# A change to a kernel

A Trainium2 kernel in raw Bass for eight cores. Each change is traced through the code before it is run; then its result is given, and at the end why.

## The inputs

From the reference program:

~~~python
kernel_name = 'mk_macaron_d1_jaxref_1024_c74e7c'
~~~

The reference program's inputs, by name, type and shape, before any split over the cores:

~~~text
L0_attn_x: float32 [8, 4096, 1024]
L0_attn_w: float32 [1024]
L0_attn_u: float32 [1024]
L0_attn_mix_k: float32 [1024]
L0_attn_mix_v: float32 [1024]
L0_attn_mix_r: float32 [1024]
L0_attn_Wk: float32 [1024, 1024]
L0_attn_Wv: float32 [1024, 1024]
L0_attn_Wr: float32 [1024, 1024]
L0_attn_Wo: float32 [1024, 1024]
L0_ffn_w_gate: float32 [4096, 1024]
L0_ffn_w_up: float32 [4096, 1024]
L0_ffn_w_down: float32 [1024, 4096]
~~~

## The kernel

This version passes the check below. Parts that the changes do not touch are left out, as marked.

~~~python
import contextlib
import numpy as np
import concourse.bass as bass
import concourse.mybir as mybir
from concourse.bass_utils import run_bass_kernel_spmd
F32 = mybir.dt.float32
BF16 = mybir.dt.bfloat16
F16 = mybir.dt.float16
F8 = mybir.dt.float8e4
ALU = mybir.AluOpType
ACT = mybir.ActivationFunctionType
AXX = mybir.AxisListType.X
P = 128
NEG = -1.0e30
RMAGIC = 12582912.0
HMAGIC = 1536.0
def _flat(t):
    return int(np.prod(t.shape[1:]))
def ap2(t, off, n, pcnt=P):
    return bass.AP(t, off, [[_flat(t), pcnt], [1, n]])
def ap3(t, off, d1, s1, d2, s2=1, pcnt=P):
    return bass.AP(t, off, [[_flat(t), pcnt], [s1, d1], [s2, d2]])
class Sig:
    def __init__(self, nc, ctx, name, table):
        self.sem = ctx.enter_context(nc.semaphore(name))
# ... lines 26 to 28 left out
    def tick(self, key=None, by=1):
        self.n += by
        if key is not None:
            self.at[key] = self.n
        return self.sem
    def val(self, key):
        return self.at[key] if self.whole else self.at.get(key, 1)
def build_pass(table, T, C, II):
    NCT = C // P
    TT = 512
    NSUB = TT // P
    NT = T // TT
    IW = 512
    NIW = II // IW
    NIC = II // P
    NST = NIW * NSUB
    ND = 8
    NJ = NIC // ND
    NW = 11
    NFIRST = 3
    UB = 4096
    XW = TT + 16
    KD = 4
    NSLOT = NCT + 2
    SLOT_FIRST = {0: 0, 1: 2, 2: 5, 3: 8, 4: 11, 5: 14, 6: 17, 7: 20, 8: 23, 9: 26}
    SLOT_LATER = {4: 0, 5: 5, 6: 10, 7: 15, 8: 20, 9: 24}
    nc = bass.Bass("TRN2", target_bir_lowering=False, dynamic_dma_scratch_size=1024)
    x_in = nc.dram_tensor("x", [T, C], F32, kind="ExternalInput").ap()
    out = nc.dram_tensor("out", [T, C], F32, kind="ExternalOutput").ap()
    wf_in = nc.dram_tensor("Wffn", [24, P, UB], F32, kind="ExternalInput").ap()
    wa_in = nc.dram_tensor("Watt", [16, P, UB // 2], F32, kind="ExternalInput").ap()
    prm_d = nc.dram_tensor("prm", [P, 5 * NCT], F32, kind="ExternalInput").ap()
    scr_f = nc.dram_tensor("scr_f", [24, P, UB], F8, kind="Internal").ap()
    scr_a = nc.dram_tensor("scr_a", [16, P, UB // 2], BF16, kind="Internal").ap()
    scr_x1 = nc.dram_tensor("scr_x1", [T, C], F32, kind="Internal").ap()
    scr_x2 = nc.dram_tensor("scr_x2", [T, C], F32, kind="Internal").ap()
    ctx = contextlib.ExitStack()
    with ctx:
        def sbt(name, shape, dt=F32):
            return ctx.enter_context(nc.sbuf_tensor(name, shape, dt))
        def sig(name):
            return Sig(nc, ctx, name, table)
        dv = sig("dve_done")
        ac = sig("act_done")
# ... lines 73 to 75 left out
        ch_in = [sig(f"chunk_landed{i}") for i in range(8)]
        q8_st = [sig(f"ternary_stored{i}") for i in range(2)]
        at_in = [sig(f"attn_chunk_landed{i}") for i in range(2)]
        at_st = [sig(f"attn_chunk_stored{i}") for i in range(2)]
        w_in = [sig(f"unit_landed{i}") for i in range(NW)]
        x_ld = sig("x_landed")
        x_st = sig("x_stored")
        xqT_in = [sig(f"xqT_landed{i}") for i in range(NSUB)]
        hqT_in = [sig(f"hqT_landed{i}") for i in range(NSUB)]
        xnT_in = [sig(f"xnT_landed{i}") for i in range(NSUB)]
        psA = ctx.enter_context(nc.psum_tensor("psA", [P, 8, 512], F32))
        def psum(bank, n, pcnt=P):
            return ap2(psA, bank * 512, n, pcnt)
# ... lines 89 to 93 left out
        ones = sbt("ones", [P, P])
        mhalf = sbt("mhalf", [P, NSUB])
        red = sbt("red", [P, 24])
        acc = sbt("acc", [P, 3])
        wmean = sbt("wmean", [P, 3])
        winv = sbt("winv", [P, 3])
        wk127 = sbt("wk127", [P, 3])
        magic = sbt("magic", [P, 1])
# ... lines 102 to 107 left out
        amax = sbt("amax", [P, NSUB])
        ainv = sbt("ainv", [P, NSUB])
        qs = sbt("qs", [P, NSUB])
        gsc = [sbt(f"gsc{f}", [P, NSUB]) for f in range(2)]
        usc = [sbt(f"usc{f}", [P, NSUB]) for f in range(2)]
        dsc = [sbt(f"dsc{f}", [P, NSUB]) for f in range(2)]
        hm = sbt("hm", [P, NSUB, NIW // 2 + 1])
        ha = sbt("ha", [P, NSUB])
        wkd = sbt("wkd", [P, 1])
        hs = sbt("hs", [P, NSUB])
        xs = sbt("xs", [P, NSUB, C])
        xqT = sbt("xqT", [P, NCT, TT], F16)
        sctx = contextlib.ExitStack()
        def sb0(name, shape, dt=F32):
            return sctx.enter_context(nc.sbuf_tensor(name, shape, dt))
        atf = [sb0(f"atf{i}", [P, UB // 2]) for i in range(2)]
        atb = [sb0(f"atb{i}", [P, UB // 2], BF16) for i in range(2)]
        sctx.close()
        kvr_sb = [sbt(nm, [P, NCT, TT], F16) for nm in ("k_sb", "v_sb", "sr_sb")]
        k_sb, v_sb, sr_sb = kvr_sb
        sctx = contextlib.ExitStack()
        wch = [sb0(f"wch{i}", [P, UB]) for i in range(8)]
        junk = sb0("junk", [P, UB], F16)
        qf = [sb0(f"qf{i}", [P, UB], F16) for i in range(2)]
        q8 = [sb0(f"q8{i}", [P, UB], F8) for i in range(2)]
        sctx.close()
        sctx = contextlib.ExitStack()
        ring = [sb0(f"ring{i}", [P, UB // 2], BF16) for i in range(NW)]
        ring8 = [r.bitcast(F8) for r in ring]
        hbuf = sb0("hbuf", [P, NSUB, II], F16)
        hqT = sb0("hqT", [P, NIC, TT], F16)
        gate = [sb0(f"gate{i}", [P, IW]) for i in range(4)]
        xnT = sb0("xnT", [P, NCT, XW], BF16)
        lrp = [sb0(f"lrp{i}", [P, NCT, TT], BF16) for i in range(2)]
        rwk = lrp[1]
        wctx = contextlib.ExitStack()
        def sb1(name, shape, dt=F32):
            return wctx.enter_context(nc.sbuf_tensor(name, shape, dt))
        ob = sb1("ob", [P, TT + 1])
        pb = sb1("pb", [P, TT + 1])
        qb = sb1("qb", [P, TT + 1])
# ... lines 149 to 153 left out
        wctx = contextlib.ExitStack()
        cen = [sb1(f"cen{i}", [P, C]) for i in range(NSUB)]
        xq = [sb1(f"xq{i}", [P, C], F16) for i in range(NSUB)]
# ... lines 157 to 159 left out
        units = []
# ... lines 161 to 171 left out
            if r >= 1:
                units += [("dn1", r - 1, k) for k in range(ND)]
        unit_no = {u: n for n, u in enumerate(units)}
        def unit_src(ph, k):
            if ph in ("gu0", "gu1"):
                return scr_f[(k % 2) * 8 + k // 2, :, :]
            if ph in ("dn0", "dn1"):
                return scr_f[16 + k, :, :]
            if ph == "kvr":
                return scr_a[k, :, :]
            return scr_a[12 + k, :, :]
        def x_rows(t, i):
            return bass.AP(t.tensor, i * TT * C, [[C, P], [P * C, NSUB], [1, C]])
        def sync_prog(e):
            e.dma_start(prm[:], prm_d[:, :]).then_inc(prm_in.tick("all", 16), 16)
            e.dma_start(xs[:], x_rows(x_in, 0)).then_inc(x_ld.tick(("lnx", 0), 16), 16)
            def chunk(m):
                e.dma_start(wch[m % 8][:], wf_in[m, :, :]).then_inc(ch_in[m % 8].tick(m, 16), 16)
            for m in range(8):
                chunk(m)
            for m in range(24):
                if m + 8 < 24:
                    e.wait_ge(dv.sem, dv.val(("t1", m)))
                    chunk(m + 8)
                e.wait_ge(dv.sem, dv.val(("tern", m)))
                e.dma_start(scr_f[m, :, :], q8[m % 2][:]).then_inc(q8_st[m % 2].tick(m, 16), 16)
            for i in range(2):
                e.wait_ge(q8_st[i].sem, q8_st[i].n)
            def cast_load(a):
                if a >= 2:
                    e.wait_ge(po.sem, po.val(("cast", a - 2)))
                e.dma_start(atf[a % 2][:], wa_in[a, :, :]).then_inc(at_in[a % 2].tick(a, 16), 16)
            def cast_store(a):
                e.wait_ge(po.sem, po.val(("cast", a)))
                e.dma_start(scr_a[a, :, :], atb[a % 2][:]).then_inc(at_st[a % 2].tick(a, 16), 16)
            def turn_xq(f, t):
                for sub in range(NSUB):
                    e.wait_ge(dv.sem, dv.val(("xq", f, t, sub)))
                    e.dma_start_transpose(ap3(xqT, sub * P, NCT, TT, P), xq[sub][:]
                                          ).then_inc(xqT_in[sub].tick((f, t), 16), 16)
            def turn_xn(t):
                for sub in range(NSUB):
                    e.wait_ge(dv.sem, dv.val(("xn", t, sub)))
                    e.dma_start_transpose(ap3(xnT, 16 + sub * P, NCT, XW, P), xn[sub][:]
                                          ).then_inc(xnT_in[sub].tick(t, 16), 16)
            def turn_hq(f, t, sub):
                e.wait_ge(dv.sem, dv.val(("hq", f, t, sub)))
                e.dma_start_transpose(ap3(hqT, sub * P, NIC, TT, P), ap2(hbuf, sub * II, II)
                                      ).then_inc(hqT_in[sub].tick((f, t), 16), 16)
            def after(ph, t, k):
                if ph in ("gu0", "gu1"):
                    f = int(ph == "gu1")
                    if k == 2 * NIW - 3:
                        turn_hq(f, t, 0)
# ... lines 226 to 231 left out
                    turn_xq(1, t - 1)
                if ph == "wo" and t == NT - 1 and k == 3:
                    turn_xq(1, t)
                if ph == "dn0" and t == 0 and k == ND - 1:
                    turn_xn(0)
                if ph == "gu1" and t + 1 < NT and k == 3:
                    turn_xn(t + 1)
                if ph == "kvr" and t + 1 < NT and k == 11:
                    turn_xq(0, t + 1)
                if ph == "gu0" and t == 0:
                    if k == 0:
                        cast_load(0)
                        cast_load(1)
                    cast_store(k)
                    if k + 2 < 16:
                        cast_load(k + 2)
                if ph == "gu0" and k == 1 and t >= 2:
                    e.wait_ge(dv.sem, dv.val(("dev", 1, t - 2, NSUB - 1)))
                    e.dma_start(x_rows(out, t - 2), xs[:]).then_inc(x_st.tick(("out", t - 2), 16), 16)
                if ph == "gu0" and k == 6 and t >= 1:
                    if t >= 2:
                        e.wait_ge(x_st.sem, x_st.val(("out", t - 2)))
                    else:
                        e.wait_ge(dv.sem, dv.val(("xread", 0, t)))
# ... lines 256 to 260 left out
                    e.wait_ge(dv.sem, dv.val(("xread", 1, t - 1)))
# ... lines 262 to 271 left out
                if ph == "dn1" and t < NT - 1 and k == 1:
                    if t + 2 < NT:
                        e.wait_ge(dv.sem, dv.val(("xread", 0, t + 2)))
# ... lines 275 to 277 left out
                    e.wait_ge(x_st.sem, x_st.val(("x2", t)))
                    e.dma_start(xs[:], x_rows(scr_x2, t)).then_inc(x_ld.tick(("d2", t), 16), 16)
                if ph == "dn1" and t == NT - 2 and k == ND - 1:
                    e.wait_ge(dv.sem, dv.val(("dev", 1, t, NSUB - 1)))
                    e.dma_start(x_rows(out, t), xs[:]).then_inc(x_st.tick(("out", t), 16), 16)
                    e.wait_ge(x_st.sem, x_st.val(("out", t)))
                    e.dma_start(xs[:], x_rows(scr_x1, t + 1)).then_inc(x_ld.tick(("wo", t + 1), 16), 16)
            e.wait_ge(dv.sem, dv.val("prep"))
            turn_xq(0, 0)
            for n, (ph, t, k) in enumerate(units):
                if n >= NW:
                    e.wait_ge(pe.sem, pe.val(("unit", n - NW)))
                    after(*units[n - NW])
                if ph in ("kvr", "wo") and t == 0:
                    a = k + (12 if ph == "wo" else 0)
                    e.wait_ge(at_st[a % 2].sem, at_st[a % 2].val(a))
                dst = ring[n % NW] if ph in ("kvr", "wo") else ring8[n % NW]
                e.dma_start(dst[:], unit_src(ph, k)).then_inc(w_in[n % NW].tick(n, 16), 16)
            for n in range(len(units) - NW, len(units)):
                e.wait_ge(pe.sem, pe.val(("unit", n)))
                after(*units[n])
            e.wait_ge(dv.sem, dv.val(("dev", 1, NT - 1, NSUB - 1)))
            e.dma_start(x_rows(out, NT - 1), xs[:]).then_inc(x_st.tick(("out", NT - 1), 16), 16)
            e.wait_ge(x_st.sem, x_st.val(("out", NT - 1)))
        def gpsimd_prog(e):
            def own():
                e.wait_ge(po.sem, po.n)
            e.memset(mhalf[:], -0.5).then_inc(po.tick(), 1)
            def root(key):
                e.wait_ge(dv.sem, dv.val(("var", key)))
                var = ap3(mv, 1, NSUB, 2, 1)
                e.tensor_scalar(ve[:], var, 1.0e-5, None, ALU.add).then_inc(po.tick(), 1)
                own()
                e.tensor_tensor(ry[:], ve[:], mhalf[:], ALU.pow).then_inc(po.tick(), 1)
                own()
                e.tensor_tensor(rt[:], ry[:], ry[:], ALU.mult).then_inc(po.tick(), 1)
                own()
                e.tensor_tensor(rt[:], rt[:], ve[:], ALU.mult).then_inc(po.tick(), 1)
                own()
                e.tensor_scalar(rt[:], rt[:], -0.5, 1.5, ALU.mult, ALU.add).then_inc(po.tick(), 1)
                own()
                e.tensor_tensor(rstd[:], ry[:], rt[:], ALU.mult).then_inc(po.tick(("rstd", key)), 1)
            root(("q", 0, 0))
            for a in range(16):
                e.wait_ge(at_in[a % 2].sem, at_in[a % 2].val(a))
                if a >= 2:
                    e.wait_ge(at_st[a % 2].sem, at_st[a % 2].val(a - 2))
                e.tensor_copy(atb[a % 2][:], atf[a % 2][:]).then_inc(po.tick(("cast", a)), 1)
            for r in range(NT + 1):
                if r >= 1:
                    root(("q", 1, r - 1))
                if r < NT:
                    root(("n", r))
                if r + 1 < NT:
                    root(("q", 0, r + 1))
        def scalar_prog(e):
            def own():
                e.wait_ge(ac.sem, ac.n)
            e.wait_ge(prm_in.sem, prm_in.val("all"))
            e.activation(wneg[:], ap2(prm, 0, NCT), ACT.Exp).then_inc(ac.tick("wexp"), 1)
            def abs_sum(m):
                e.wait_ge(ch_in[m % 8].sem, ch_in[m % 8].val(m))
                own()
                e.activation(junk[:], wch[m % 8][:], ACT.Abs, accum_out=red[:, m:m + 1]
                             ).then_inc(ac.tick(("abs", m)), 1)
            for nb in range(0, 8, 2):
                abs_sum(nb)
            for m in range(24):
                if m % 8 == 0:
                    e.wait_ge(dv.sem, dv.val(("winv", m // 8)))
                if m % 2:
                    e.wait_ge(dv.sem, dv.val(("abs", m)))
                e.activation(wch[m % 8][:], wch[m % 8][:], ACT.Identity, bias=magic[:],
                             scale=winv[:, m // 8:m // 8 + 1]).then_inc(ac.tick(("scaled", m)), 1)
                if m < 16 and m % 8 in (2, 4, 6):
                    abs_sum(m + 6)
                if m < 16 and m % 8 == 7:
                    abs_sum(m + 7)
            gate_free = [0] * 4
            def wkv_slot(t, i):
                if i < NCT:
                    b = i % 2
                    e.wait_ge(dv.sem, dv.val(("A", t, i)))
                    e.activation(ap2(eb[b], 0, 4 * TT), ap2(eb[b], 0, 4 * TT), ACT.Exp
                                 ).then_inc(ac.tick(("ex", t, i)), 1)
                if 1 <= i <= NCT:
                    b = (i - 1) % 2
                    e.wait_ge(dv.sem, dv.val(("B", t, i - 1)))
                    e.activation(dn[b][:], dn[b][:], ACT.Ln).then_inc(ac.tick(), 1)
                    own()
                    e.activation(dn[b][:], dn[b][:], ACT.Exp, scale=-1.0
                                 ).then_inc(ac.tick(("rec", t, i - 1)), 1)
            def gu(f, t, side=None):
                for n in range(NST):
                    iw, sub = n // NSUB, n % NSUB
                    e.wait_ge(pe.sem, pe.val(("g", f, t, n)))
                    if gate_free[n % 4]:
                        e.wait_ge(dv.sem, gate_free[n % 4])
                    e.activation(gate[n % 4][:], psum(2 * (n % 4), IW), ACT.Silu,
                                 scale=gsc[f][:, sub:sub + 1]).then_inc(ac.tick(("gate", f, t, n)), 1)
                    gate_free[n % 4] = dv.val(("h", f, t, n))
                    if side is not None:
                        side(n)
            for r in range(NT + 1):
                s0 = KD if r >= 2 else 0
                starts = SLOT_LATER if r >= 2 else SLOT_FIRST
                def wkv_side(n):
                    for i in range(s0, NCT + 1):
                        if starts[i + 1] == n:
                            wkv_slot(r - 1, i)
                if r < NT:
                    gu(0, r, wkv_side if r >= 1 else None)
                else:
                    for i in range(s0, NCT + 1):
                        wkv_slot(r - 1, i)
                if r >= 1:
                    gu(1, r - 1)
                if r < NT:
                    for m in range(3):
                        for dch in range(NCT):
                            e.wait_ge(pe.sem, pe.val(("kvr", r, m, dch)))
                            e.activation(ap2(kvr_sb[m], dch * TT, TT), psum((m * NCT + dch) % 8, TT),
                                         ACT.Sigmoid if m == 2 else ACT.Copy
                                         ).then_inc(ac.tick(("kvr", r, m, dch)), 1)
                if 1 <= r < NT:
                    for i in range(KD):
                        wkv_slot(r, i)
        def vector_prog(e):
            def own():
                e.wait_ge(dv.sem, dv.n)
# ... lines 408 to 411 left out
            e.memset(stQ[:], 0.0).then_inc(dv.tick(), 1)
            e.wait_ge(ac.sem, ac.val("wexp"))
            e.tensor_scalar(wneg[:], wneg[:], -1.0, None, ALU.mult).then_inc(dv.tick(), 1)
            def abs_sum(m):
                e.wait_ge(ch_in[m % 8].sem, ch_in[m % 8].val(m))
                e.tensor_reduce(red[:, m:m + 1], wch[m % 8][:], AXX, ALU.add,
                                apply_absolute_value=True).then_inc(dv.tick(("abs", m)), 1)
            for nb in range(1, 8, 2):
                abs_sum(nb)
            for m in range(24):
                oi = m // 8
                if m % 8 == 0:
                    e.wait_ge(ac.sem, ac.val(("abs", m + 6)))
                    own()
                    e.tensor_reduce(acc[:, oi:oi + 1], red[:, m:m + 8], AXX, ALU.add
                                    ).then_inc(dv.tick(("acc", oi)), 1)
                    e.wait_ge(pe.sem, pe.val(("sum", oi)))
                    e.tensor_scalar(wmean[:, oi:oi + 1], psum(oi, 1), 1.0 / (C * II), 1.0e-5,
                                    ALU.mult, ALU.max).then_inc(dv.tick(), 1)
                    own()
                    e.reciprocal(winv[:, oi:oi + 1], wmean[:, oi:oi + 1]
                                 ).then_inc(dv.tick(("winv", oi)), 1)
                    if oi < 2:
                        e.tensor_scalar(wk127[:, oi:oi + 1], wmean[:, oi:oi + 1], 1.0 / 127.0, None,
                                        ALU.mult).then_inc(dv.tick(), 1)
                    else:
                        e.tensor_scalar(wkd[:], wmean[:, 2:3], 0.5, None, ALU.mult).then_inc(dv.tick(), 1)
                b = m % 2
                e.wait_ge(ac.sem, ac.val(("scaled", m)))
                e.tensor_scalar(qf[b][:], wch[m % 8][:], RMAGIC, 1.0, ALU.subtract, ALU.min
                                ).then_inc(dv.tick(("t1", m)), 1)
                own()
                if m >= 2:
                    e.wait_ge(q8_st[b].sem, q8_st[b].val(m - 2))
                e.tensor_scalar(q8[b][:], qf[b][:], -1.0, None, ALU.max, saturate=False
                                ).then_inc(dv.tick(("tern", m)), 1)
                if m < 16 and m % 8 in (3, 5, 7):
                    abs_sum(m + 6)
                if m < 16 and m % 8 == 7:
                    abs_sum(m + 8)
            for i in range(2):
                e.wait_ge(q8_st[i].sem, q8_st[i].n)
            e.memset(hm[:], 0.0).then_inc(dv.tick("prep"), 1)
            own()
            def stats(key):
                for sub in range(NSUB):
                    for j in range(2):
                        e.bn_stats(st6[:, sub, 6 * j:6 * j + 6], ap2(xs, sub * C + 512 * j, 512)
                                   ).then_inc(dv.tick(), 1)
                    yield
                own()
                for sub in range(NSUB):
                    e.bn_aggr(mv[:, sub, :], ap3(st6, sub * 12, 2, 6, 6)
                              ).then_inc(dv.tick(("var", key)), 1)
                yield
            def ln_quant(f, t):
                for _ in stats(("q", f, t)):
                    pass
                own()
                for sub in range(NSUB):
                    e.tensor_scalar(cen[sub][:], ap2(xs, sub * C, C), mv[:, sub, 0:1], None,
                                    ALU.subtract).then_inc(dv.tick(("xread", f, t)), 1)
                own()
                for sub in range(NSUB):
                    e.tensor_reduce(amax[:, sub:sub + 1], cen[sub][:], AXX, ALU.max,
                                    apply_absolute_value=True).then_inc(dv.tick(), 1)
                own()
                e.wait_ge(po.sem, po.val(("rstd", ("q", f, t))))
                e.tensor_tensor(amax[:], amax[:], rstd[:], ALU.mult).then_inc(dv.tick(), 1)
                own()
                e.tensor_scalar(amax[:], amax[:], 1.0e-5, None, ALU.max).then_inc(dv.tick(), 1)
                own()
                e.reciprocal(ainv[:], amax[:]).then_inc(dv.tick(), 1)
                e.tensor_scalar(gsc[f][:], amax[:], wk127[:, 0:1], None, ALU.mult).then_inc(dv.tick(), 1)
                e.tensor_scalar(usc[f][:], amax[:], wk127[:, 1:2], None, ALU.mult).then_inc(dv.tick(), 1)
                own()
                e.scalar_tensor_tensor(qs[:], ainv[:], 127.0, rstd[:], ALU.mult, ALU.mult
                                       ).then_inc(dv.tick(), 1)
                own()
                for sub in range(NSUB):
                    e.tensor_scalar(xq[sub][:], cen[sub][:], qs[:, sub:sub + 1], HMAGIC,
                                    ALU.mult, ALU.add).then_inc(dv.tick(), 1)
                    own()
                    e.tensor_scalar(xq[sub][:], xq[sub][:], HMAGIC, None, ALU.subtract
                                    ).then_inc(dv.tick(("xq", f, t, sub)), 1)
# ... lines 497 to 597 left out
                e.wait_ge(ac.sem, ac.val(("kvr", t, 2, NCT - 1)))
# ... lines 599 to 602 left out
            def wkv_slot(t, i):
                if i == 0:
                    wkv_begin(t)
                if i < NCT:
                    yield from wkv_A(t, i)
                if 1 <= i <= NCT:
                    yield from wkv_B(t, i - 1)
                if i >= 2:
                    yield from wkv_C(t, i - 2)
            def wkv(t, i0, i1):
                for i in range(i0, i1):
                    yield from wkv_slot(t, i)
            def wkv_paced(t, starts, pace):
                step = 0
                for i, at in starts.items():
                    while step < at:
                        yield
                        step += 1
                    k = 0
                    for _ in wkv_slot(t, i):
                        k += 1
                        if k % pace == 0:
                            yield
                            step += 1
# ... lines 627 to 648 left out
                    e.wait_ge(ac.sem, ac.val(("gate", f, t, n)))
# ... lines 650 to 670 left out
            def down_out(f, t):
                for sub in range(NSUB):
                    e.wait_ge(pe.sem, pe.val(("dn", f, t, sub)))
                    e.scalar_tensor_tensor(ap2(xs, sub * C, C), psum(2 * sub, C), dsc[f][:, sub:sub + 1],
                                           ap2(xs, sub * C, C), ALU.mult, ALU.add
                                           ).then_inc(dv.tick(("dev", f, t, sub)), 1)
            e.wait_ge(x_ld.sem, x_ld.val(("lnx", 0)))
            ln_quant(0, 0)
            for r in range(NT + 1):
                s0 = KD if r >= 2 else 0
                if r < NT:
                    gu(0, r, iter(()) if r == 0 else wkv_paced(r - 1, SLOT_FIRST, 3) if r == 1
                       else wkv_paced(r - 1, SLOT_LATER, 2), 1)
                else:
                    for _ in wkv(r - 1, s0, NSLOT):
                        pass
                if r >= 1:
                    e.wait_ge(x_ld.sem, x_ld.val(("wo", r - 1)))
                    for sub in range(NSUB):
                        e.wait_ge(pe.sem, pe.val(("wo", r - 1, sub)))
                        e.tensor_tensor(ap2(xs, sub * C, C), psum(2 * sub, C), ap2(xs, sub * C, C), ALU.add
                                        ).then_inc(dv.tick(("x2", r - 1, sub)), 1)
                    own()
                    ln_quant(1, r - 1)
                if r < NT:
                    if r:
                        e.wait_ge(x_ld.sem, x_ld.val(("d1", r)))
                    down_out(0, r)
                    own()
                if r >= 1:
# ... lines 701 to 705 left out
                    e.wait_ge(pe.sem, pe.val(("kvr", r, 0, NCT - 1)))
# ... lines 707 to 711 left out
                if r >= 1:
                    if r < NT:
                        for _ in wkv(r, 0, KD):
                            pass
                        e.wait_ge(x_ld.sem, x_ld.val(("d2", r - 1)))
                    down_out(1, r - 1)
        def tensor_prog(e):
            e.wait_ge(dv.sem, dv.val("ones"))
            for oi in range(3):
                e.wait_ge(dv.sem, dv.val(("acc", oi)))
                e.matmul(psum(oi, 1), ones[:], acc[:, oi:oi + 1], start=True, stop=True
                         ).then_inc(pe.tick(("sum", oi)), 1)
            dv_out = [0] * 8
            ac_out = [0] * 8
            def bank(b):
                if dv_out[b]:
                    e.wait_ge(dv.sem, dv_out[b])
                if ac_out[b]:
                    e.wait_ge(ac.sem, ac_out[b])
                dv_out[b] = ac_out[b] = 0
                return b
            def landed(u):
                n = unit_no[u]
                e.wait_ge(w_in[n % NW].sem, w_in[n % NW].val(n))
                return n % NW
            def used(u):
                pe.at[("unit", unit_no[u])] = pe.n
            def gu(f, t):
                ph = f"gu{f}"
                for iw in range(NIW):
                    for sub in range(NSUB):
                        n = iw * NSUB + sub
                        b = 2 * (n % 4)
                        if iw == 0:
                            e.wait_ge(xqT_in[sub].sem, xqT_in[sub].val((f, t)))
                        for j, nm_ in ((0, "g"), (1, "u")):
                            s = landed((ph, t, 2 * iw + j)) if sub == 0 else unit_no[(ph, t, 2 * iw + j)] % NW
                            bank(b + j)
                            for ct in range(NCT):
                                mm = e.matmul(psum(b + j, IW), ap2(xqT, ct * TT + sub * P, P),
                                              bass.AP(ring8[s], ct * IW, [[UB, P], [1, IW]]),
                                              start=(ct == 0), stop=(ct == NCT - 1))
                            mm.then_inc(pe.tick((nm_, f, t, n)), 1)
                            if sub == NSUB - 1:
                                used((ph, t, 2 * iw + j))
                        ac_out[b] = ac.val(("gate", f, t, n))
                        dv_out[b + 1] = dv.val(("h", f, t, n))
            def down(f, t):
                ph = f"dn{f}"
                def block(k, sub):
                    s = unit_no[(ph, t, k)] % NW
                    for j in range(NJ):
                        for cw in range(2):
                            mm = e.matmul(psum(2 * sub + cw, 512),
                                          ap2(hqT, (k * NJ + j) * TT + sub * P, P),
                                          bass.AP(ring8[s], j * C + cw * 512, [[UB, P], [1, 512]]),
                                          start=(k == 0 and j == 0), stop=(k == ND - 1 and j == NJ - 1))
                    mm.then_inc(pe.tick(("dn", f, t, sub)), 1)
                    if sub == NSUB - 1:
                        used((ph, t, k))
# ... lines 772 to 842 left out
def kernel(L0_attn_x, L0_attn_w, L0_attn_u, L0_attn_mix_k, L0_attn_mix_v,
# ... lines 844 to 846 left out
    B, T, C = x.shape
    II = int(L0_ffn_w_gate.shape[0])
    def rows_units(w):
        w = np.asarray(w, np.float32).reshape(8, 512, 8, 128)
        return w.transpose(0, 3, 2, 1).reshape(8, 128, 4096)
    def cols_units(w, n):
        w = np.asarray(w, np.float32).reshape(C, n, -1, 128)
        return w.transpose(1, 3, 2, 0).reshape(n, 128, -1)
    def proj_units(w):
        w = np.asarray(w, np.float32).reshape(4, 2, 128, 8, 128)
        return w.transpose(0, 4, 1, 3, 2).reshape(4, 128, 2048)
# ... lines 858 to 875 left out
~~~

## The check

Each version is built for the chip and then run in the instruction-level simulator with its race detector on. The run must end, and the outputs must be finite and agree with the reference within bounds. A version can fail by a data race, a semaphore race, a deadlock, NaN or inf, wrong values, a read of memory that it has not written, or a refusal by the build. The simulator fills memory that was never written with NaN and refuses most reads of bytes that still belong to an earlier tile. The race detector takes semaphore waits and drains, with what follows from them, as order. Queue order serves between TensorE's matmuls and transposes, except in the row-tile case below; on another engine it does not order a compute instruction's write after an earlier compute instruction's read, whatever the distance. It also counts as data races, when nothing orders them, two engines on one PSUM bank and 32-partition quadrant, reads included; two matmuls from different row tiles of one tiling mode into one bank and quadrant; and two Pool instructions in which different Q7 cores both read or both write the same 16 partitions, the cores being counted from each operand's start partition. A wait on an engine's compute instruction covers its earlier compute instructions. Most reads of SBUF or PSUM bytes last written under another tensor's name are refused, padding included.

## Change 1, to the kernel above

~~~diff
--- before.py
+++ after.py
@@ -45,11 +45,13 @@
     ND = 8
     NJ = NIC // ND
     NW = 11
+    NW0 = 5
     NFIRST = 3
     UB = 4096
     XW = TT + 16
     KD = 4
     NSLOT = NCT + 2
+    SUM_BANK = (0, 1, 6)
     SLOT_FIRST = {0: 0, 1: 2, 2: 5, 3: 8, 4: 11, 5: 14, 6: 17, 7: 20, 8: 23, 9: 26}
     SLOT_LATER = {4: 0, 5: 5, 6: 10, 7: 15, 8: 20, 9: 24}
     nc = bass.Bass("TRN2", target_bir_lowering=False, dynamic_dma_scratch_size=1024)
@@ -114,6 +116,7 @@
         hm = sbt("hm", [P, NSUB, NIW // 2 + 1])
         ha = sbt("ha", [P, NSUB])
         wkd = sbt("wkd", [P, 1])
+        prepd = sbt("prepd", [P, 1])
         hs = sbt("hs", [P, NSUB])
         xs = sbt("xs", [P, NSUB, C])
         xqT = sbt("xqT", [P, NCT, TT], F16)
@@ -123,26 +126,34 @@
         atf = [sb0(f"atf{i}", [P, UB // 2]) for i in range(2)]
         atb = [sb0(f"atb{i}", [P, UB // 2], BF16) for i in range(2)]
         sctx.close()
+        sctx = contextlib.ExitStack()
+        atw = sb0("atw", [P, UB])
+        junk = sb0("junk", [P, UB], F16)
+        sctx.close()
         kvr_sb = [sbt(nm, [P, NCT, TT], F16) for nm in ("k_sb", "v_sb", "sr_sb")]
         k_sb, v_sb, sr_sb = kvr_sb
         sctx = contextlib.ExitStack()
-        wch = [sb0(f"wch{i}", [P, UB]) for i in range(8)]
-        junk = sb0("junk", [P, UB], F16)
-        qf = [sb0(f"qf{i}", [P, UB], F16) for i in range(2)]
-        q8 = [sb0(f"q8{i}", [P, UB], F8) for i in range(2)]
-        sctx.close()
-        sctx = contextlib.ExitStack()
-        ring = [sb0(f"ring{i}", [P, UB // 2], BF16) for i in range(NW)]
+        ring = [sb0(f"ring{i}", [P, UB // 2], BF16) for i in range(NW0)]
+        gate = [sb0(f"gate{i}", [P, IW]) for i in range(4)]
+        lctx = contextlib.ExitStack()
+        cen0 = [lctx.enter_context(nc.sbuf_tensor(f"cen0{i}", [P, C], F32)) for i in range(NSUB)]
+        xq0 = [lctx.enter_context(nc.sbuf_tensor(f"xq0{i}", [P, C], F16)) for i in range(NSUB)]
+        lctx.close()
+        hbuf = sb0("hbuf", [P, NSUB, II], F16)
+        wctx = contextlib.ExitStack()
+        def sb1(name, shape, dt=F32):
+            return wctx.enter_context(nc.sbuf_tensor(name, shape, dt))
+        wch = [ap2(sb1(f"wch{i}", [P, UB]), 0, UB) for i in range(6)] + [ap2(atw, 0, UB), ap2(xs, 0, UB)]
+        qf = sb1("qf", [P, UB], F16)
+        q8 = [sb1(f"q8{i}", [P, UB], F8) for i in range(2)]
+        wctx.close()
+        ring += [sb0(f"ring{i}", [P, UB // 2], BF16) for i in range(NW0, NW)]
         ring8 = [r.bitcast(F8) for r in ring]
-        hbuf = sb0("hbuf", [P, NSUB, II], F16)
         hqT = sb0("hqT", [P, NIC, TT], F16)
-        gate = [sb0(f"gate{i}", [P, IW]) for i in range(4)]
         xnT = sb0("xnT", [P, NCT, XW], BF16)
         lrp = [sb0(f"lrp{i}", [P, NCT, TT], BF16) for i in range(2)]
         rwk = lrp[1]
         wctx = contextlib.ExitStack()
-        def sb1(name, shape, dt=F32):
-            return wctx.enter_context(nc.sbuf_tensor(name, shape, dt))
         ob = sb1("ob", [P, TT + 1])
         pb = sb1("pb", [P, TT + 1])
         qb = sb1("qb", [P, TT + 1])
@@ -172,6 +183,13 @@
             if r >= 1:
                 units += [("dn1", r - 1, k) for k in range(ND)]
         unit_no = {u: n for n, u in enumerate(units)}
+        N0 = 2 * NIW
+        def slot(n):
+            return n % NW0 if n < N0 else (5, 6, 7, 8, 9, 10, 1, 2, 3, 4, 0)[(n - N0) % NW]
+        def before(n):
+            if n < N0:
+                return n - NW0
+            return N0 - NW0 + n - N0 - (NW - NW0) if n < N0 + NW else n - NW
         def unit_src(ph, k):
             if ph in ("gu0", "gu1"):
                 return scr_f[(k % 2) * 8 + k // 2, :, :]
@@ -186,17 +204,10 @@
             e.dma_start(prm[:], prm_d[:, :]).then_inc(prm_in.tick("all", 16), 16)
             e.dma_start(xs[:], x_rows(x_in, 0)).then_inc(x_ld.tick(("lnx", 0), 16), 16)
             def chunk(m):
-                e.dma_start(wch[m % 8][:], wf_in[m, :, :]).then_inc(ch_in[m % 8].tick(m, 16), 16)
-            for m in range(8):
-                chunk(m)
-            for m in range(24):
-                if m + 8 < 24:
-                    e.wait_ge(dv.sem, dv.val(("t1", m)))
-                    chunk(m + 8)
+                e.dma_start(wch[m % 8], wf_in[m, :, :]).then_inc(ch_in[m % 8].tick(m, 16), 16)
+            def ternary_store(m):
                 e.wait_ge(dv.sem, dv.val(("tern", m)))
                 e.dma_start(scr_f[m, :, :], q8[m % 2][:]).then_inc(q8_st[m % 2].tick(m, 16), 16)
-            for i in range(2):
-                e.wait_ge(q8_st[i].sem, q8_st[i].n)
             def cast_load(a):
                 if a >= 2:
                     e.wait_ge(po.sem, po.val(("cast", a - 2)))
@@ -204,10 +215,10 @@
             def cast_store(a):
                 e.wait_ge(po.sem, po.val(("cast", a)))
                 e.dma_start(scr_a[a, :, :], atb[a % 2][:]).then_inc(at_st[a % 2].tick(a, 16), 16)
-            def turn_xq(f, t):
+            def turn_xq(f, t, src=xq):
                 for sub in range(NSUB):
                     e.wait_ge(dv.sem, dv.val(("xq", f, t, sub)))
-                    e.dma_start_transpose(ap3(xqT, sub * P, NCT, TT, P), xq[sub][:]
+                    e.dma_start_transpose(ap3(xqT, sub * P, NCT, TT, P), src[sub][:]
                                           ).then_inc(xqT_in[sub].tick((f, t), 16), 16)
             def turn_xn(t):
                 for sub in range(NSUB):
@@ -218,7 +229,14 @@
                 e.wait_ge(dv.sem, dv.val(("hq", f, t, sub)))
                 e.dma_start_transpose(ap3(hqT, sub * P, NIC, TT, P), ap2(hbuf, sub * II, II)
                                       ).then_inc(hqT_in[sub].tick((f, t), 16), 16)
+            CAST_AT = ([("gu0", k) for k in range(11, 16)] + [("dn0", k) for k in range(5)]
+                       + [("dn0", k // 2) for k in range(10, 16)])
             def after(ph, t, k):
+                for a in range(16) if t == 0 else ():
+                    if CAST_AT[a] == (ph, k):
+                        cast_store(a)
+                        if a + 2 < 16:
+                            cast_load(a + 2)
                 if ph in ("gu0", "gu1"):
                     f = int(ph == "gu1")
                     if k == 2 * NIW - 3:
@@ -232,19 +250,14 @@
                     turn_xq(1, t - 1)
                 if ph == "wo" and t == NT - 1 and k == 3:
                     turn_xq(1, t)
+                if ph == "gu0" and t == 0 and k == 15:
+                    e.dma_start(xs[:], x_rows(x_in, 0)).then_inc(x_ld.tick(("d1", 0), 16), 16)
                 if ph == "dn0" and t == 0 and k == ND - 1:
                     turn_xn(0)
                 if ph == "gu1" and t + 1 < NT and k == 3:
                     turn_xn(t + 1)
                 if ph == "kvr" and t + 1 < NT and k == 11:
                     turn_xq(0, t + 1)
-                if ph == "gu0" and t == 0:
-                    if k == 0:
-                        cast_load(0)
-                        cast_load(1)
-                    cast_store(k)
-                    if k + 2 < 16:
-                        cast_load(k + 2)
                 if ph == "gu0" and k == 1 and t >= 2:
                     e.wait_ge(dv.sem, dv.val(("dev", 1, t - 2, NSUB - 1)))
                     e.dma_start(x_rows(out, t - 2), xs[:]).then_inc(x_st.tick(("out", t - 2), 16), 16)
@@ -282,17 +295,47 @@
                     e.dma_start(x_rows(out, t), xs[:]).then_inc(x_st.tick(("out", t), 16), 16)
                     e.wait_ge(x_st.sem, x_st.val(("out", t)))
                     e.dma_start(xs[:], x_rows(scr_x1, t + 1)).then_inc(x_ld.tick(("wo", t + 1), 16), 16)
-            e.wait_ge(dv.sem, dv.val("prep"))
-            turn_xq(0, 0)
-            for n, (ph, t, k) in enumerate(units):
-                if n >= NW:
-                    e.wait_ge(pe.sem, pe.val(("unit", n - NW)))
-                    after(*units[n - NW])
+            used_up = [0]
+            def unit_load(n):
+                ph, t, k = units[n]
+                if before(n) >= 0:
+                    e.wait_ge(pe.sem, pe.val(("unit", before(n))))
+                    while used_up[0] <= before(n):
+                        used_up[0] += 1
+                        after(*units[used_up[0] - 1])
+                if t == 0 and ph in ("gu0", "dn0"):
+                    m = (k % 2) * 8 + k // 2 if ph == "gu0" else 16 + k
+                    e.wait_ge(q8_st[m % 2].sem, q8_st[m % 2].val(m))
                 if ph in ("kvr", "wo") and t == 0:
                     a = k + (12 if ph == "wo" else 0)
                     e.wait_ge(at_st[a % 2].sem, at_st[a % 2].val(a))
-                dst = ring[n % NW] if ph in ("kvr", "wo") else ring8[n % NW]
-                e.dma_start(dst[:], unit_src(ph, k)).then_inc(w_in[n % NW].tick(n, 16), 16)
+                dst = ring[slot(n)] if ph in ("kvr", "wo") else ring8[slot(n)]
+                e.dma_start(dst[:], unit_src(ph, k)).then_inc(w_in[slot(n)].tick(n, 16), 16)
+            for m in range(7):
+                chunk(m)
+            e.wait_ge(dv.sem, dv.val(("xread", 0, 0)))
+            chunk(7)
+            for m in range(16):
+                e.wait_ge(dv.sem, dv.val(("t1", m)))
+                chunk(m + 8)
+                ternary_store(m)
+                if m == 0:
+                    turn_xq(0, 0, xq0)
+                if 9 <= m <= 11:
+                    unit_load(2 * (m - 9))
+                    if m < 11:
+                        unit_load(2 * (m - 9) + 1)
+            for n in range(NW0, N0):
+                unit_load(n)
+                if n >= 11:
+                    ternary_store(n + 5)
+            for m in range(21, 24):
+                ternary_store(m)
+            e.wait_ge(dv.sem, dv.val("prep"))
+            cast_load(0)
+            cast_load(1)
+            for n in range(N0, len(units)):
+                unit_load(n)
             for n in range(len(units) - NW, len(units)):
                 e.wait_ge(pe.sem, pe.val(("unit", n)))
                 after(*units[n])
@@ -317,12 +360,14 @@
                 e.tensor_scalar(rt[:], rt[:], -0.5, 1.5, ALU.mult, ALU.add).then_inc(po.tick(), 1)
                 own()
                 e.tensor_tensor(rstd[:], ry[:], rt[:], ALU.mult).then_inc(po.tick(("rstd", key)), 1)
-            root(("q", 0, 0))
-            for a in range(16):
+            def cast(a):
                 e.wait_ge(at_in[a % 2].sem, at_in[a % 2].val(a))
                 if a >= 2:
                     e.wait_ge(at_st[a % 2].sem, at_st[a % 2].val(a - 2))
                 e.tensor_copy(atb[a % 2][:], atf[a % 2][:]).then_inc(po.tick(("cast", a)), 1)
+            root(("q", 0, 0))
+            for a in range(16):
+                cast(a)
             for r in range(NT + 1):
                 if r >= 1:
                     root(("q", 1, r - 1))
@@ -338,21 +383,34 @@
             def abs_sum(m):
                 e.wait_ge(ch_in[m % 8].sem, ch_in[m % 8].val(m))
                 own()
-                e.activation(junk[:], wch[m % 8][:], ACT.Abs, accum_out=red[:, m:m + 1]
+                e.activation(junk[:], wch[m % 8], ACT.Abs, accum_out=red[:, m:m + 1]
                              ).then_inc(ac.tick(("abs", m)), 1)
+            def scaled(m):
+                if m % 8 == 0:
+                    e.wait_ge(dv.sem, dv.val(("winv", m // 8)))
+                if m % 2 and m < 16:
+                    e.wait_ge(dv.sem, dv.val(("abs", m)))
+                own()
+                e.activation(wch[m % 8], wch[m % 8], ACT.Identity, bias=magic[:],
+                             scale=winv[:, m // 8:m // 8 + 1]).then_inc(ac.tick(("scaled", m)), 1)
             for nb in range(0, 8, 2):
                 abs_sum(nb)
-            for m in range(24):
-                if m % 8 == 0:
-                    e.wait_ge(dv.sem, dv.val(("winv", m // 8)))
-                if m % 2:
-                    e.wait_ge(dv.sem, dv.val(("abs", m)))
-                e.activation(wch[m % 8][:], wch[m % 8][:], ACT.Identity, bias=magic[:],
-                             scale=winv[:, m // 8:m // 8 + 1]).then_inc(ac.tick(("scaled", m)), 1)
-                if m < 16 and m % 8 in (2, 4, 6):
+            for m in range(8):
+                scaled(m)
+                if m in (2, 4, 6):
                     abs_sum(m + 6)
-                if m < 16 and m % 8 == 7:
-                    abs_sum(m + 7)
+            abs_sum(14)
+            for m in range(8, 11):
+                scaled(m)
+            def prep_side(n):
+                if n < 5:
+                    scaled(11 + n)
+                elif n < 19 and (n - 5) % 2 == 0:
+                    abs_sum(16 + (n - 5) // 2)
+                elif n == 18:
+                    abs_sum(23)
+                elif 20 <= n < 28:
+                    scaled(16 + n - 20)
             gate_free = [0] * 4
             def wkv_slot(t, i):
                 if i < NCT:
@@ -386,12 +444,15 @@
                         if starts[i + 1] == n:
                             wkv_slot(r - 1, i)
                 if r < NT:
-                    gu(0, r, wkv_side if r >= 1 else None)
+                    gu(0, r, wkv_side if r >= 1 else prep_side)
                 else:
                     for i in range(s0, NCT + 1):
                         wkv_slot(r - 1, i)
                 if r >= 1:
                     gu(1, r - 1)
+                if r == 0:
+                    for i in range(2):
+                        e.wait_ge(at_st[i].sem, at_st[i].val(14 + i))
                 if r < NT:
                     for m in range(3):
                         for dch in range(NCT):
@@ -414,45 +475,48 @@
             e.tensor_scalar(wneg[:], wneg[:], -1.0, None, ALU.mult).then_inc(dv.tick(), 1)
             def abs_sum(m):
                 e.wait_ge(ch_in[m % 8].sem, ch_in[m % 8].val(m))
-                e.tensor_reduce(red[:, m:m + 1], wch[m % 8][:], AXX, ALU.add,
+                e.tensor_reduce(red[:, m:m + 1], wch[m % 8], AXX, ALU.add,
                                 apply_absolute_value=True).then_inc(dv.tick(("abs", m)), 1)
-            for nb in range(1, 8, 2):
-                abs_sum(nb)
-            for m in range(24):
-                oi = m // 8
-                if m % 8 == 0:
-                    e.wait_ge(ac.sem, ac.val(("abs", m + 6)))
-                    own()
-                    e.tensor_reduce(acc[:, oi:oi + 1], red[:, m:m + 8], AXX, ALU.add
-                                    ).then_inc(dv.tick(("acc", oi)), 1)
-                    e.wait_ge(pe.sem, pe.val(("sum", oi)))
-                    e.tensor_scalar(wmean[:, oi:oi + 1], psum(oi, 1), 1.0 / (C * II), 1.0e-5,
-                                    ALU.mult, ALU.max).then_inc(dv.tick(), 1)
-                    own()
-                    e.reciprocal(winv[:, oi:oi + 1], wmean[:, oi:oi + 1]
-                                 ).then_inc(dv.tick(("winv", oi)), 1)
-                    if oi < 2:
-                        e.tensor_scalar(wk127[:, oi:oi + 1], wmean[:, oi:oi + 1], 1.0 / 127.0, None,
-                                        ALU.mult).then_inc(dv.tick(), 1)
-                    else:
-                        e.tensor_scalar(wkd[:], wmean[:, 2:3], 0.5, None, ALU.mult).then_inc(dv.tick(), 1)
+            def weight_mean(oi):
+                e.wait_ge(ac.sem, ac.val(("abs", 8 * oi + (7 if oi == 2 else 6))))
+                own()
+                e.tensor_reduce(acc[:, oi:oi + 1], red[:, 8 * oi:8 * oi + 8], AXX, ALU.add
+                                ).then_inc(dv.tick(("acc", oi)), 1)
+                e.wait_ge(pe.sem, pe.val(("sum", oi)))
+                e.tensor_scalar(wmean[:, oi:oi + 1], psum(SUM_BANK[oi], 1), 1.0 / (C * II), 1.0e-5,
+                                ALU.mult, ALU.max).then_inc(dv.tick(("summed", oi)), 1)
+                own()
+                e.reciprocal(winv[:, oi:oi + 1], wmean[:, oi:oi + 1]).then_inc(dv.tick(("winv", oi)), 1)
+                if oi < 2:
+                    e.tensor_scalar(wk127[:, oi:oi + 1], wmean[:, oi:oi + 1], 1.0 / 127.0, None,
+                                    ALU.mult).then_inc(dv.tick(), 1)
+                else:
+                    e.tensor_scalar(wkd[:], wmean[:, 2:3], 0.5, None, ALU.mult).then_inc(dv.tick(), 1)
+            def ternary(m):
                 b = m % 2
+                own()
                 e.wait_ge(ac.sem, ac.val(("scaled", m)))
-                e.tensor_scalar(qf[b][:], wch[m % 8][:], RMAGIC, 1.0, ALU.subtract, ALU.min
+                e.tensor_scalar(qf[:], wch[m % 8], RMAGIC, 1.0, ALU.subtract, ALU.min
                                 ).then_inc(dv.tick(("t1", m)), 1)
                 own()
                 if m >= 2:
                     e.wait_ge(q8_st[b].sem, q8_st[b].val(m - 2))
-                e.tensor_scalar(q8[b][:], qf[b][:], -1.0, None, ALU.max, saturate=False
+                e.tensor_scalar(q8[b][:], qf[:], -1.0, None, ALU.max, saturate=False
                                 ).then_inc(dv.tick(("tern", m)), 1)
-                if m < 16 and m % 8 in (3, 5, 7):
-                    abs_sum(m + 6)
-                if m < 16 and m % 8 == 7:
-                    abs_sum(m + 8)
-            for i in range(2):
-                e.wait_ge(q8_st[i].sem, q8_st[i].n)
-            e.memset(hm[:], 0.0).then_inc(dv.tick("prep"), 1)
-            own()
+            def prep_rest():
+                for m in range(10, 16):
+                    ternary(m)
+                    yield
+                for _ in range(12):
+                    yield
+                weight_mean(2)
+                yield
+                for m in range(16, 24):
+                    ternary(m)
+                    yield
+                for i in range(2):
+                    e.wait_ge(q8_st[i].sem, q8_st[i].val(22 + i))
+                e.memset(prepd[:], 0.0).then_inc(dv.tick("prep"), 1)
             def stats(key):
                 for sub in range(NSUB):
                     for j in range(2):
@@ -464,7 +528,7 @@
                     e.bn_aggr(mv[:, sub, :], ap3(st6, sub * 12, 2, 6, 6)
                               ).then_inc(dv.tick(("var", key)), 1)
                 yield
-            def ln_quant(f, t):
+            def ln_quant(f, t, cen=cen, xq=xq):
                 for _ in stats(("q", f, t)):
                     pass
                 own()
@@ -482,8 +546,9 @@
                 e.tensor_scalar(amax[:], amax[:], 1.0e-5, None, ALU.max).then_inc(dv.tick(), 1)
                 own()
                 e.reciprocal(ainv[:], amax[:]).then_inc(dv.tick(), 1)
-                e.tensor_scalar(gsc[f][:], amax[:], wk127[:, 0:1], None, ALU.mult).then_inc(dv.tick(), 1)
-                e.tensor_scalar(usc[f][:], amax[:], wk127[:, 1:2], None, ALU.mult).then_inc(dv.tick(), 1)
+                if t or f:
+                    e.tensor_scalar(gsc[f][:], amax[:], wk127[:, 0:1], None, ALU.mult).then_inc(dv.tick(), 1)
+                    e.tensor_scalar(usc[f][:], amax[:], wk127[:, 1:2], None, ALU.mult).then_inc(dv.tick(), 1)
                 own()
                 e.scalar_tensor_tensor(qs[:], ainv[:], 127.0, rstd[:], ALU.mult, ALU.mult
                                        ).then_inc(dv.tick(), 1)
@@ -675,11 +740,27 @@
                                            ap2(xs, sub * C, C), ALU.mult, ALU.add
                                            ).then_inc(dv.tick(("dev", f, t, sub)), 1)
             e.wait_ge(x_ld.sem, x_ld.val(("lnx", 0)))
-            ln_quant(0, 0)
+            ln_quant(0, 0, cen0, xq0)
+            for nb in range(1, 8, 2):
+                abs_sum(nb)
+            weight_mean(0)
+            for m in range(8):
+                ternary(m)
+                if m in (3, 5, 7):
+                    abs_sum(m + 6)
+            abs_sum(15)
+            weight_mean(1)
+            own()
+            e.tensor_scalar(gsc[0][:], amax[:], wk127[:, 0:1], None, ALU.mult).then_inc(dv.tick("gsc0"), 1)
+            e.tensor_scalar(usc[0][:], amax[:], wk127[:, 1:2], None, ALU.mult).then_inc(dv.tick(), 1)
+            for m in range(8, 10):
+                ternary(m)
+            for sub in range(NSUB):
+                e.wait_ge(xqT_in[sub].sem, xqT_in[sub].val((0, 0)))
             for r in range(NT + 1):
                 s0 = KD if r >= 2 else 0
                 if r < NT:
-                    gu(0, r, iter(()) if r == 0 else wkv_paced(r - 1, SLOT_FIRST, 3) if r == 1
+                    gu(0, r, prep_rest() if r == 0 else wkv_paced(r - 1, SLOT_FIRST, 3) if r == 1
                        else wkv_paced(r - 1, SLOT_LATER, 2), 1)
                 else:
                     for _ in wkv(r - 1, s0, NSLOT):
@@ -693,8 +774,7 @@
                     own()
                     ln_quant(1, r - 1)
                 if r < NT:
-                    if r:
-                        e.wait_ge(x_ld.sem, x_ld.val(("d1", r)))
+                    e.wait_ge(x_ld.sem, x_ld.val(("d1", r)))
                     down_out(0, r)
                     own()
                 if r >= 1:
@@ -717,10 +797,13 @@
                     down_out(1, r - 1)
         def tensor_prog(e):
             e.wait_ge(dv.sem, dv.val("ones"))
-            for oi in range(3):
+            def weight_sum(oi):
                 e.wait_ge(dv.sem, dv.val(("acc", oi)))
-                e.matmul(psum(oi, 1), ones[:], acc[:, oi:oi + 1], start=True, stop=True
+                e.matmul(psum(SUM_BANK[oi], 1), ones[:], acc[:, oi:oi + 1], start=True, stop=True
                          ).then_inc(pe.tick(("sum", oi)), 1)
+            weight_sum(0)
+            weight_sum(1)
+            e.wait_ge(dv.sem, dv.val(("summed", 1)))
             dv_out = [0] * 8
             ac_out = [0] * 8
             def bank(b):
@@ -732,8 +815,8 @@
                 return b
             def landed(u):
                 n = unit_no[u]
-                e.wait_ge(w_in[n % NW].sem, w_in[n % NW].val(n))
-                return n % NW
+                e.wait_ge(w_in[slot(n)].sem, w_in[slot(n)].val(n))
+                return slot(n)
             def used(u):
                 pe.at[("unit", unit_no[u])] = pe.n
             def gu(f, t):
@@ -745,7 +828,7 @@
                         if iw == 0:
                             e.wait_ge(xqT_in[sub].sem, xqT_in[sub].val((f, t)))
                         for j, nm_ in ((0, "g"), (1, "u")):
-                            s = landed((ph, t, 2 * iw + j)) if sub == 0 else unit_no[(ph, t, 2 * iw + j)] % NW
+                            s = landed((ph, t, 2 * iw + j)) if sub == 0 else slot(unit_no[(ph, t, 2 * iw + j)])
                             bank(b + j)
                             for ct in range(NCT):
                                 mm = e.matmul(psum(b + j, IW), ap2(xqT, ct * TT + sub * P, P),
@@ -756,10 +839,14 @@
                                 used((ph, t, 2 * iw + j))
                         ac_out[b] = ac.val(("gate", f, t, n))
                         dv_out[b + 1] = dv.val(("h", f, t, n))
+                        if f == 0 and t == 0 and n == 18:
+                            bank(6)
+                            weight_sum(2)
+                            dv_out[6] = dv.val(("summed", 2))
             def down(f, t):
                 ph = f"dn{f}"
                 def block(k, sub):
-                    s = unit_no[(ph, t, k)] % NW
+                    s = slot(unit_no[(ph, t, k)])
                     for j in range(NJ):
                         for cw in range(2):
                             mm = e.matmul(psum(2 * sub + cw, 512),
~~~

### Trace

1. The diff, in order.
- Constants: NW0 = 5, SUM_BANK = (0, 1, 6).
- SBUF: adds prepd; atw and junk take the atf/atb/kvr_sb bytes. The ring splits into 0–4 and 5–10. cen0/xq0 lie under hbuf; wch0–5, qf and q8 lie under ring5 onward; chunks 6 and 7 use atw and xs.
- slot()/before() replace n % NW and n - NW.
- Sync: preparation, unit loads and casts interleave; xs is reloaded as ("d1", 0).
- Pool: cast() becomes a function, same order.
- ACT: scaled() with own(), prep_side inside gu(0, 0), a wait on at_st before kvr.
- DVE: weight_mean, ternary, prep_rest; the hm memset goes; gsc/usc for tile 0 come late.
- PE: weight_sum(2) moves into gu after n == 18.

2. Space. C = 1024, II = 4096, UB = 4096. xs 16384, xqT 8192 and kvr_sb 24576 make 49152 B. Above them: ring0–4 20480, gate 8192, hbuf 32768, wch0–5 98304, qf 8192, q8 8192, together 176128. The sum is 225280 B. With 224 KiB active and the 1024 B scratch that the code requests, 228352 B remain, leaving 3072 for the small tensors. The printed small ones (ones 512, red 96, hm 80, prm 160 and others of 4 to 32 B) total well under 2 KiB even with some padding; a few declarations are left out. The later phase reaches 143616 + work bytes, where cen and xq alone give 168192. No overrun is shown.

3. Do the overlays hold on the early side? Chunk 7 overwrites xs after `dv.val(("xread", 0, 0))`, the last cen subtraction, which covers bn_stats too. cen0/xq0 are overwritten by hbuf in gu(0, 0); DVE first waits `xqT_in[sub].val((0, 0))` for all four, so the transposes have read xq0, and ternary's own() covers cen0. gate and ring0–4 share bytes with nothing live. Closed.

4. Late side. ring5–8 lie on wch0, ring9–10 and hqT on wch1 to wch3. Slots for n < 16 are n % 5, so 0–4. n = 16 takes slot 5, issued after `dv.val("prep")`. That memset follows ternary(23) and waits on q8_st 22 and 23. The hqT transpose hooks at k = 13, reached when before(n) = 13, n = 24, also after prep. cast_load(0) overwrites atw after prep as well. junk was last written by ACT abs 23, which weight_mean(2) awaited; Pool writes atb only after at_in. Closed.

5. Slot reuse. before(22) = 11, slot(22) = 1 and 11 % 5 = 1. before(23) = 12, slot 2. before(26) = 15, slot 0. n = 27 gives 16, slot 5. n = 5 gives 0, slot 0. Each reload awaits the slot's last reader, and that reader awaited w_in, so the semaphore cannot be met early. Slots 5–10 at n = 16..21 have no earlier unit.

6. Chunk cycle. chunk(m+8) waits t1(m); t1(m) waited scaled(m); scaled waits DVE abs for odd m < 16 and own() for ACT abs. Chunks 16–23 are summed on ACT alone: n = 5, 7, ..., 17 give 16..22 and n = 18 gives 23. Trip m = 2: abs 8 follows scaled 2 and needs t1(0), which needs scaled 0. Trip m = 7: DVE abs 15 needs chunk 15 after t1(7). qf is single, but both ternary operations are preceded by own(). q8 waits on store m − 2. Closed.

7. Can preparation inside gu(0, 0) deadlock? The body of DVE gu is partly left out; the side generator appears to advance once per n. ternary 10–15 take steps 0–5, weight_mean(2) step 18, ternary 16–23 steps 19–26, prep step 27; NST = 32.
- n = 0 needs units 0 and 1, loaded at sync m == 9 after stores 0 and 8. DVE runs ternary 8 and 9 before gu. n = 4 needs units 2 and 3, at m == 10 after ternary 10 (step 0). n = 8 needs unit 5, after the loop reaches t1(15) at step 5.
- ternary(16) at step 19 waits for scaled(16), issued after gate 20. Does this look ahead too far? Gate 20 needs g(20), units 10 and 11, and h(16). Unit 11 waits on PE unit 6 (n = 15) and is issued before ternary_store(16). DVE has done h(16) by step 19. It moves.
- ternary(20) at step 23 needs gate 24, units 12 and 13: issued after stores 16 and 17, made at steps 19 and 20. Unit 13 needs unit 8, used at n = 19. It moves.
- ternary(22) needs store 20, after unit 15, which needs unit 10, used at n = 23. It moves.

8. Moved sum. After n = 18 (banks 4 and 5), bank(6) awaits gate 15. weight_sum(2) waits acc 2, which needs ACT abs 23 after gate 18, whose matmul was issued already. n = 19 waits `dv.val(("summed", 2))` before bank 6. Sums 0 and 1 use banks 0 and 1, and PE waits summed 1 before gu. No collision and no cycle.

9. Are gsc[0]/usc[0] ready? They follow weight_mean(1) and own(), before ternary 8. Sync loads unit 0 only after t1(9); PE awaits that unit and ACT awaits g(0). For usc on DVE, the own() in ternary(8) serves. amax is untouched in between. Closed.

10. xs for down_out(0, 0): after(gu0, 0, 15) reloads it at n = 26, after prep, so chunk 23 has been read; down_out now waits ("d1", 0). The earlier x_ld count was consumed by the lnx wait. Closed.

11. Casts. CAST_AT begins at gu0 k = 11, run in unit_load(22), after cast_load(0) and (1). kvr units are taken to follow dn0 at n = 24; that list is partly left out. k = 0 then sees index 13, with casts 0–2 stored; k = 9 at n = 33 sees index 22, and cast 9 was stored at dn0 k = 4. Stores 14 and 15 go at dn0 k = 7, before any sync wait on a kvr unit, so ACT's wait on at_st 14 and 15 ends before it overwrites atb with kvr_sb. cast(a+2) waits at_st(a), so no count mixes stores.

12. Removed: `e.memset(hm[:], 0.0)` with the prep tick. Does anyone need the zeros? quant_h is left out. hm has NIW // 2 + 1 = 5 columns, which could all be written per tile (three pairs and two singles) or include a zero seed. The printed lines show the memset as the prep marker, and prepd takes that role, necessary now that hm is live during preparation. No printed read shows a need, though it stays the open point.

13. Weighing. No race, cycle or stale read follows from the printed lines. The riskiest new access is the hqT and ring5–10 writes over wch, closed by `e.wait_ge(dv.sem, dv.val("prep"))`. The residual doubts are hm's initial zeros (NaN) and the unseen gu stepping. The forecast is a pass.

Verdict before the run: it passes the check (chance of passing: 77 in 100).

### Result

The version passed the check. It also gave the right result on a Trainium2 chip.

## Why change 1 passed

A near version failed with a data race:

~~~text
RaceCondition: Single-core race (core 0)
WRITE(k_sb) without proper synchronization with prior op READ(atf0) which is Pool instruction #32, but this WRITE is only synchronized with Pool instructions through #31.
Prior Instruction I-1787 :  PL TensorCopy out=[dt.bfloat16@atb0_set:[[2048, 128], [1, 2048]]] in=[dt.float32@atf0_set:[[2048, 128], [1, 2048]]]  update:S[pool_done]++1
Current Instruction I-2259 : ACT Activation out=[dt.float16@k_sb_set:[[4096, 128], [1, 512]]] in=[dt.float32@psA_set:[[4096, 128], [1, 512]], 0, 1, 0] func=ActivationFunctionType.Copy  update:S[act_done]++1
~~~

From that version to this one:

~~~diff
--- before.py
+++ after.py
@@ -230,7 +230,12 @@
                 e.dma_start_transpose(ap3(hqT, sub * P, NIC, TT, P), ap2(hbuf, sub * II, II)
                                       ).then_inc(hqT_in[sub].tick((f, t), 16), 16)
-            CAST_AT = ([("gu0", k) for k in range(11, 16)] + [("dn0", k) for k in range(ND)]
-                       + [("kvr", k) for k in range(3)])
+            CAST_AT = ([("gu0", k) for k in range(11, 16)] + [("dn0", k) for k in range(5)]
+                       + [("dn0", k // 2) for k in range(10, 16)])
             def after(ph, t, k):
+                for a in range(16) if t == 0 else ():
+                    if CAST_AT[a] == (ph, k):
+                        cast_store(a)
+                        if a + 2 < 16:
+                            cast_load(a + 2)
                 if ph in ("gu0", "gu1"):
                     f = int(ph == "gu1")
@@ -254,9 +259,4 @@
                 if ph == "kvr" and t + 1 < NT and k == 11:
                     turn_xq(0, t + 1)
-                if t == 0 and (ph, k) in CAST_AT:
-                    a = CAST_AT.index((ph, k))
-                    cast_store(a)
-                    if a + 2 < 16:
-                        cast_load(a + 2)
                 if ph == "gu0" and k == 1 and t >= 2:
                     e.wait_ge(dv.sem, dv.val(("dev", 1, t - 2, NSUB - 1)))
@@ -367,5 +367,5 @@
                 e.tensor_copy(atb[a % 2][:], atf[a % 2][:]).then_inc(po.tick(("cast", a)), 1)
             root(("q", 0, 0))
-            for a in range(14):
+            for a in range(16):
                 cast(a)
             for r in range(NT + 1):
@@ -374,7 +374,4 @@
                 if r < NT:
                     root(("n", r))
-                if r == 0:
-                    cast(14)
-                    cast(15)
                 if r + 1 < NT:
                     root(("q", 0, r + 1))
@@ -454,4 +451,7 @@
                 if r >= 1:
                     gu(1, r - 1)
+                if r == 0:
+                    for i in range(2):
+                        e.wait_ge(at_st[i].sem, at_st[i].val(14 + i))
                 if r < NT:
                     for m in range(3):
~~~

The delicate place is the end of the attention-weight cast. `atf`, `atb` and `kvr_sb` share 24576 bytes: atf0 lies under k_sb, atf1 under v_sb, both atb under sr_sb. ACT may write them only when the Pool casts have read `atf` and the stores have read `atb`.

`e.wait_ge(at_st[i].sem, at_st[i].val(14 + i))` before the kvr loop holds this. Store 14 waits for cast 14, store 15 for cast 15, and a full count means the DMA has finished.

The near version had no such wait and ran casts 14 and 15 after `root(("n", r))`. Its message names a Pool TensorCopy from atf0 and an ACT write of k_sb, ordered only through Pool #31. The pair is printed; that the copy is cast 14 is likely. #31 is then the last instruction of the root, whose rstd the kvr inputs likely need (that path is left out).

Now `for a in range(16)` puts every cast before that root, and CAST_AT places the last stores at dn0 k = 7, ahead of any sync wait on the use of a kvr unit, so the ACT wait can end. The rule, from the check's statement, is that semaphore waits order engines sharing bytes.

The trace in hindsight. Step 7 asks slightly too much: gate 20 and gate 24 wait for their g matmuls, which need units 10 and 12; units 11 and 13 feed the u matmuls that follow. Step 11 decided the point the near run tests: CAST_AT gives stores 14 and 15 at dn0 k = 7, and ACT waits for them. It spoke only of `atb`. The first bytes overwritten are atf0, by k_sb; they are covered because store 14 waits for cast 14.

Steps 7, 11 and 12 rested partly on left-out lines: the gu stepping, the place of the kvr units, and the need for hm's zeros. The pass settles that these cause no deadlock, race or NaN in the run. Step 2's space doubt is settled by the build.

To carry over. When staging buffers share bytes with later tensors and their last casts and stores move later, check that the first writer of the new tensors waits on the last staging stores, and that those stores do not depend on that writer.
